# A change to a kernel

A Trainium2 kernel in raw Bass. Each change is traced through the code before it is run; then its result is given, and at the end why.

## The inputs

From the reference program:

~~~python
kernel_name = 'mk_metaformer_d2_conv_nchw128_r4_d44d09'
~~~

The reference program's inputs, by name, type and shape:

~~~text
x: float32 [8, 32, 24, 24]
L0_conv_W_trans: float32 [96, 32]
L0_ffn_gate_w: float32 [16, 32]
L0_ffn_gate_b: float32 [16]
L0_ffn_weight1: float32 [16, 33, 128]
L0_ffn_weight2: float32 [16, 129, 32]
L1_conv_Wconv: float32 [32, 32]
L1_conv_bconv: float32 [32]
L1_conv_Wa: float32 [81, 81]
L1_conv_ba: float32 [81]
L1_conv_Wb: float32 [81, 81]
L1_conv_bb: float32 [81]
L1_conv_Wc: float32 [81, 81]
L1_conv_bc: float32 [81]
L1_ffn_ffn_w1: float32 [33, 19, 32, 128]
L1_ffn_ffn_b1: float32 [33, 19, 128]
L1_ffn_ffn_w2: float32 [33, 19, 128, 32]
L1_ffn_ffn_b2: float32 [33, 19, 32]
L1_ffn_wq: float32 [33, 19, 32, 32]
L1_ffn_wk: float32 [33, 19, 32, 32]
L1_ffn_wv: float32 [33, 19, 32, 32]
L1_ffn_wo: float32 [33, 19, 32, 32]
L1_ffn_attn_mask: bool [33, 19]
L1_ffn_ffn_mask: bool [33, 19]
~~~

## The kernel

This version passes the check below. Parts that the changes do not touch are left out, as marked.

~~~python
from contextlib import ExitStack
import concourse.bass as bass
import numpy as np
from concourse import mybir
B, C, HH, WW = 8, 32, 24, 24
S = HH * WW
P = 128
TB = P // C
T = B // TB
HS = S // 2
HEADS, HD, NBR = 4, C // 4, 9
PW = WW + 2
QS = S // 4
TRI = 3
E_, H1, K_ = 16, 128, 8
SC_, NCH = 96, S // 96
FULL, TAIL = S // P, S % P
R, NP = 9, 3
R2, NPT = R * R, NP * NP
RV = HH // NP
V2 = RV * RV
BAND = NP * V2
GRP = P // NPT
NGRP = -(-B * C // GRP)
GW = GRP * NPT
ALL = NGRP - 1
END = B * C - ALL * GRP
GW_END = END * NPT
NB_, NOPS = 33, 19
MWORDS = -(-NB_ * NOPS // 4)
NONE = 4 * 1000
INV = 1.0 / R
_COLS = [("idn", P), ("cen", P), ("mean", T * 32), ("heads", T * P), ("hsum", T * 32), ("own", B), ("blk", GW), ("blk_end", GW_END),
# ... lines 34 to 38 left out
NCST = _o
# ... lines 40 to 42 left out
    def put(name, a):
        t[:a.shape[0], OFF[name][0]:OFF[name][0] + a.shape[1]] = a
# ... lines 45 to 69 left out
def row_table():
    return 4 * np.arange(NB_ * NOPS, dtype=np.float32)[None, :]
def metaformer(nc, x, L0_conv_W_trans, L0_ffn_gate_w, L0_ffn_gate_b, L0_ffn_weight1, L0_ffn_weight2,
# ... lines 73 to 76 left out
    ALU, ACT, AX = mybir.AluOpType, mybir.ActivationFunctionType, mybir.AxisListType
    ctx = ExitStack()
    with ctx:
        def sb(name, shape, dt=f32):
            return ctx.enter_context(nc.sbuf_tensor(name, shape, dt))
        def sem(name):
            return ctx.enter_context(nc.semaphore(name))
        cst = sb("cst", [P, NCST])
        def con(name, rows=P, first=0):
            return cst[first:first + rows, OFF[name][0]:OFF[name][1]]
        idn = con("idn")
        prods = sb("prods", [P, T, NBR + 1, S])
        x_in = prods[:, :, NBR, :]
        xs = [None] + [sb(f"x{i}", [P, T, S]) for i in (1, 2, 3)]
        sq = sb("sq", [P, T, S])
        xc = sb("xc", [P, T, S])
        std = sb("std", [P, QS])
        rstd = sb("rstd", [P, QS])
# ... lines 95 to 114 left out
        pick = sb("pick", [P, S])
# ... lines 116 to 121 left out
        pool_bd = sb("pool_bd", [P, TB, TB * B])
        ew1 = sb("ew1", [P, TB, H1])
        eb1 = sb("eb1", [E_, H1])
        ew2 = sb("ew2", [P, E_, C])
        eb2 = sb("eb2", [E_, C])
        hid_x = sb("hid_x", [H1, E_, 32])
        eout_bd = sb("eout_bd", [P, B, C])
        wa = sb("wa", [R2, V2 + 1])
        wb = sb("wb", [R2, V2 + 1])
        wc = sb("wc", [R2, V2 + 1])
# ... lines 132 to 152 left out
        both = sb("both", [1, NB_ * NOPS])
# ... lines 154 to 179 left out
        PS = ctx.enter_context(nc.psum_tensor("PS", [P, 8, 512], f32))
        x_ld = [sem(f"x_ld{i}") for i in range(3)]
        c0_in, c1_in, c2_in, gb_ld, w_ld, wconv_ld, ew_ld, mask_ld, out_st = (
            sem(n) for n in ("c0_in", "c1_in", "c2_in", "gb_ld", "w_ld", "wconv_ld", "ew_ld", "mask_ld", "out_st"))
# ... lines 184 to 187 left out
        xc_rdy, xc_copied, sq_rdy, var_rdy, std_rdy, rstd_rdy, rwide_rdy, y_rdy = (
            sem(n) for n in ("xc_rdy", "xc_copied", "sq_rdy", "var_rdy", "std_rdy", "rstd_rdy", "rwide_rdy", "y_rdy"))
# ... lines 190 to 194 left out
        x1_part, x1_half, x1_rdy, x2_rdy, x3_rdy = (
            sem(n) for n in ("x1_part", "x1_half", "x1_rdy", "x2_rdy", "x3_rdy"))
# ... lines 197 to 199 left out
        pick_rdy, pickT_done, pickT_rdy, pool_done, pool_dve, pool_act, hid_done, hid_rdy = (
            sem(n) for n in ("pick_rdy", "pickT_done", "pickT_rdy", "pool_done", "pool_dve", "pool_act", "hid_done",
                             "hid_rdy"))
        eo_done, eobd_rdy, scat_done = (sem(n) for n in ("eo_done", "eobd_rdy", "scat_done"))
        pT_done, xT_rdy, u_done, u_rdy, gram_done, gram_rdy, cval_rdy, yv_done, yv_rdy, back_done = (
            sem(n) for n in ("pT_done", "xT_rdy", "u_done", "u_rdy", "gram_done", "gram_rdy", "cval_rdy", "yv_done",
                             "yv_rdy", "back_done"))
# ... lines 207 to 209 left out
        fb1_ld, x3b_rdy, fw_free, f1_done, relu_rdy, z_done, fin_rdy = (
            sem(n) for n in ("fb1_ld", "x3b_rdy", "fw_free", "f1_done", "relu_rdy", "z_done", "fin_rdy"))
        waited = sem("waited")
        at_pe, at_dve, at_act = (sem(n) for n in ("at_pe", "at_dve", "at_act"))
        def half(t, first=0, step=2):
            return PS[:, first + step * t:first + step * t + 2, 0:HS]
        def quarters(a, t):
            return a[:, t, 0:S].rearrange("p (q s) -> p q s", q=4)
        def wide(t, first):
            return PS[:, first:first + 4, t * QS:(t + 1) * QS]
        def band_of(t, q):
            return cst[32 * q:32 * q + 32, OFF["heads"][0] + P * t:OFF["heads"][0] + P * (t + 1)]
        XB, VB = ((0, 2), (2, 0), (0, 2), (0, 2)), 4
        def cut(a, t):
            return a[:, t, 0:S].rearrange("p (g s) -> p g s", g=2)
        def patches(a, i):
            return a.rearrange("p (r i c j) -> p i j r c", r=RV, i=NP, c=RV)[:, i, :, :, :]
        def band(first, i):
            return PS[:, first + i // 2, (i % 2) * BAND:(i % 2 + 1) * BAND].rearrange("p (j r c) -> p j r c", j=NP, r=RV)
        def rows24(a):
            return a.rearrange("p g (r c) -> p g r c", c=WW)
        def inner(a, t):
            return a[:, t, 1:1 + HH, 1:1 + WW].rearrange("p (g r) c -> p g r c", g=2)
        QKV = [(0, 0, 0), (1, 0, 2), (0, 1, 4), (1, 1, 6), (2, 0, 0), (2, 1, 4)]
        Q_BANK = 0
        SCORE = (2, 3, 6)
        WT, WG = HS, HS + 96
        RING = ((0, 1), (4, 5), (6, 7))
        SUM_BANK = 7
        NDVE = 6
        GROUPS = T * NBR // TRI
        def ring(p):
            return RING[p % len(RING)]
        def taps(a, t, q, dy):
            v = a[:, t, 6 * q + dy:6 * q + dy + 6, 0:WW]
            return bass.AP(v.tensor, v.offset, [v.ap[0], [1, TRI], [PW, 6], [1, WW]])
        QUADS = [(g, min(4, NGRP - g)) for g in range(0, NGRP, 4)]
        GRAM_BANK = [0, 1, 2, 3, 4]
        CVAL_BANK = [5, 6, 7, 0, 1]
        YV_BANK = [5, 6, 7, 2, 3]
        BACK_BANK = [0, 4]
        PICK_BANK = (7, 0)
        PROB_BANK = 2
        HID_BANK = (0, 2, 6)
        PAIRS = -(-NPT // 2)
        APE_I, ADVE_I, AACT_I = 3, 7, 1
        APE_B, ADVE_B, AACT_B = 2 + NCH * APE_I, 3 + NCH * ADVE_I, NCH * AACT_I
        FW_DMAS = 16 * 2
        ADVE_R = 1 + B * ADVE_B
        def pool_src(j, e):
            a = PS[j * C:(j + 1) * C, 3, 0:T * E_ * TB].rearrange("c (t g e b) -> c e b g t", t=T, b=TB, e=TB)
            return a[:, e, j, :, :]
        def pool_dst(j, e):
            a = pool_bd[e * C:(e + 1) * C, :, :].rearrange("c g (e t b) -> c e b g t", e=TB, t=T)
            return a[:, e, j, :, :]
        def gate_cols(j):
            a = gate_bd[j * C:(j + 1) * C, 0, j:j + 1]
            return bass.AP(a.tensor, a.offset, [a.ap[0], [P + TB, T], [B, E_]])
        def hid_cells():
            a = hid_x[:, 0, 0:B]
            return bass.AP(a.tensor, a.offset, [a.ap[0], [TB * 32, TB], [32 + B, TB], [1, B]])
        def flat2(a):
            return a.rearrange("p (g s) -> p g s", g=2)
        x_sem = (None, x1_rdy, x2_rdy, x3_rdy)
        y_sem = (y_rdy, y_rdy, y_rdy, h_upd)
        def pair(i):
            return min(2, NPT - 2 * i)
        def runs(a, i):
            return a[:, 0:ALL * GW].rearrange("k (g q) -> k g q", q=GW)[:, :, 2 * i * GRP:(2 * i + pair(i)) * GRP]
        def by_patch(a, i):
            return a[:, 0:ALL * GW].rearrange("k (g p j) -> k p g j", g=ALL, p=NPT)[:, 2 * i:2 * i + pair(i), :, :]
        def tail(a, i):
            return a[:, ALL * GW + 2 * i * END:ALL * GW + (2 * i + pair(i)) * END]
        def gw_of(g):
            return GW if g < NGRP - 1 else GW_END
        def wait_for(eng, signal, value):
            eng.wait_ge(signal, value)
            if not isinstance(value, int):
                eng.sem_inc(waited, 1)
        def band_add(vec, t, i):
            px = slice(i * BAND, (i + 1) * BAND)
            return vec.tensor_tensor(patches(y[:, t, :], i), xs[3][:, t, px].rearrange("p (j r c) -> p j r c", j=NP, r=RV),
                                     h[:, t, px].rearrange("p (j r c) -> p j r c", j=NP, r=RV), ALU.add)
        def final_add(vec, t):
            for i in range(NP):
                last = band_add(vec, t, i)
            last.then_inc(fin_rdy, 1)
        block = ctx.enter_context(nc.Block())
        @block.sync
        def _(sp):
# ... lines 300 to 310 left out
            for i, (w, b) in enumerate(((L1_conv_Wa, L1_conv_ba), (L1_conv_Wb, L1_conv_bb), (L1_conv_Wc, L1_conv_bc))):
                dst = (wa, wb, wc)[i]
                sp.dma_start(dst[:, 0:V2].rearrange("o (r c) -> o r c", r=RV),
                             w.rearrange("o (r c) -> o r c", r=R)[:, 0:RV, 0:RV]).then_inc(wconv_ld, 16)
                sp.dma_start(dst[:, V2:V2 + 1], b.rearrange("(p o) -> p o", o=1)).then_inc(wconv_ld, 16)
            sp.dma_start(bc_rows[:, :].rearrange("k (b c) -> k b c", c=C),
                         L1_conv_bconv.partition_broadcast(V2).unsqueeze(1).to_broadcast([V2, B, C])).then_inc(wconv_ld, 16)
            for e in range(TB):
                sp.dma_start(ew1[e * C:(e + 1) * C, :, :],
                             L0_ffn_weight1[e::TB, 0:C, :].rearrange("g c h -> c g h")).then_inc(ew_ld, 16)
            sp.dma_start(eb1[:, :], L0_ffn_weight1[:, C, :]).then_inc(ew_ld, 16)
            sp.dma_start(ew2[:, :, :], L0_ffn_weight2[:, 0:H1, :].rearrange("e h c -> h e c")).then_inc(ew_ld, 16)
            sp.dma_start(eb2[:, :], L0_ffn_weight2[:, H1, :]).then_inc(ew_ld, 16)
            steps, cr, row_no = (sp.alloc_register(n) for n in ("sp_steps", "sp_code", "sp_row"))
            sp.reg_mov(steps, 0)
            sp.wait_ge(border0, 1)
# ... lines 327 to 332 left out
                def of_step(w):
                    if len(w.shape) == 4:
                        return w.rearrange("b o c d -> (b o) c d")[bass.ds(rw, 1), :, :].rearrange("o c d -> (o c) d")
                    return w.rearrange("b o c -> (b o) c")[bass.ds(rw, 1), :].rearrange("o c -> c o")
# ... lines 337 to 356 left out
        def _(pool):
# ... lines 358 to 389 left out
            def tap(n):
                return prods[:, n // NBR, n % NBR, :]
            def into(a, b):
                return nc.gpsimd.tensor_tensor(tap(a), tap(a), tap(b), ALU.add).then_inc(padd_rdy, 1)
# ... lines 394 to 408 left out
            into(15, 16)
            pool.wait_ge(padd_rdy, 8)
            pool.wait_ge(vadd_rdy, 1)
            done = 0
            for t, parts, full in ((0, (0, 2, 3, 6, 8), x1_half), (1, (9, 12, 14, 15), x1_rdy)):
                total = xs[1][:, t, :]
                nc.gpsimd.tensor_tensor(total, x_in[:, t, :], tap(parts[0]), ALU.add).then_inc(x1_part, 1)
                for n in parts[1:]:
                    done += 1
                    pool.wait_ge(x1_part, done)
                    last = nc.gpsimd.tensor_tensor(total, total, tap(n), ALU.add)
                    last.then_inc(*((x1_part, 1) if n != parts[-1] else (full, 1)))
            pool.wait_ge(mask_ld, 16 * 3)
            nc.gpsimd.tensor_copy(maskf[:, :, :], mask8[:, :, 0:NB_ * NOPS]).then_inc(code_st, 1)
            pool.wait_ge(code_st, 1)
            am, fm = maskf[:, 0, :], maskf[:, 1, :]
            nc.gpsimd.tensor_tensor(both[:, :], am, fm, ALU.mult)
            nc.gpsimd.tensor_tensor(anyf[:, :], am, fm, ALU.add).then_inc(code_st, 1)
            pool.wait_ge(code_st, 2)
            bits = code[:, :, :].rearrange("p b o -> p (b o)")
            nc.gpsimd.tensor_tensor(bits, anyf[:, :], am, ALU.add).then_inc(code_st, 1)
            pool.wait_ge(code_st, 3)
            nc.gpsimd.tensor_tensor(anyf[:, :], anyf[:, :], both[:, :], ALU.subtract).then_inc(code_st, 1)
            nc.gpsimd.tensor_tensor(bits, bits, rowc[:, :], ALU.add).then_inc(code_st, 1)
            pool.wait_ge(code_st, 5)
            nc.gpsimd.tensor_scalar(bits, bits, -float(NONE), None, ALU.add).then_inc(code_st, 1)
            pool.wait_ge(code_st, 6)
            nc.gpsimd.tensor_tensor(bits, bits, anyf[:, :], ALU.mult).then_inc(code_st, 1)
            pool.wait_ge(code_st, 7)
            nc.gpsimd.tensor_scalar(bits, bits, float(NONE), None, ALU.add).then_inc(code_st, 1)
            for t in range(T):
                pool.wait_ge(h_upd, t + 1)
                pool.wait_ge(x3_rdy, t + 1)
                final_add(nc.gpsimd, t)
        @block.tensor
        def _(pe):
            def keep_clock(n, bank):
                for i in range(n):
                    nc.tensor.matmul(PS[:, bank, 0:HS], sq[:, 0, 0:P], sq[:, 0, 0:HS], start=True, stop=True)
            def centre(i, src, t):
                for g in range(2):
                    pe.wait_ge(*((x_ld[(g, 2)[t]], 16) if i == 0 else (x_sem[i], t + 1)))
                    nc.tensor.matmul(PS[:, XB[i][t] + g, 0:HS], con("cen"), cut(src, t)[:, g, :],
                                     start=True, stop=True).then_inc(xc_rdy, 1)
            def variances(i):
                mean = con("mean").rearrange("p (t m) -> p t m", t=T)
                for t in range(T):
                    for q in range(4):
                        if q % 2 == 0:
                            pe.wait_ge(sq_rdy, 2 * (T * i + t) + q // 2 + 1)
                        last = nc.tensor.matmul(PS[32 * q:32 * q + 32, VB, 0:QS], mean[:, t, :], sq[:, t, q * QS:(q + 1) * QS],
                                                start=(t == 0), stop=(t == T - 1), skip_group_check=True)
                last.then_inc(var_rdy, 1)
                keep_clock(2, VB + 1)
            def widen(i):
                pe.wait_ge(rstd_rdy, i + 1)
                for t in range(T):
                    for q in range(4):
                        last = nc.tensor.matmul(PS[:, VB + q, t * QS:(t + 1) * QS], band_of(t, q), rstd[32 * q:32 * q + 32, :],
                                                start=True, stop=True, skip_group_check=True)
                last.then_inc(rwide_rdy, 1)
            def layernorm(i, src):
                for t in range(T):
                    centre(i, src, t)
                variances(i)
                widen(i)
# ... lines 475 to 487 left out
            def qkv_product(i):
                w, t, bank = QKV[i]
                pe.wait_ge(y_rdy, t + 1)
                if i == 0:
                    pe.wait_ge(wT_copied, 2)
                if i == 1:
                    pe.wait_ge(xc_copied, T)
                if i >= 4:
                    pe.wait_ge(prod_rdy, NDVE * (i - 3))
                for g in range(2):
                    last = nc.tensor.matmul(PS[:, bank + g, 0:HS], qkv_bd[:, w, :], cut(y, t)[:, g, :], start=True, stop=True)
                last.then_inc(qkv_done, 1)
# ... lines 500 to 525 left out
            def sums(m):
                pe.wait_ge(sexp_rdy, m + 1)
                for n in range(m * TRI, (m + 1) * TRI):
                    last = nc.tensor.matmul(PS[:, SUM_BANK, 0:QS], idn, att[:, n, :], start=(n == 0), stop=(n == NBR - 1),
                                            skip_group_check=True)
                if m == NBR // TRI - 1:
                    last.then_inc(ssum_rdy, 1)
            def add_in(t, src, first=False, last=False):
                for g in range(2):
                    done = nc.tensor.matmul(PS[:, XB[1][t] + g, 0:HS], con("cen"), src[:, g * HS:(g + 1) * HS],
                                            start=first, stop=last, skip_group_check=True)
                    if last:
                        done.then_inc(xc_rdy, 1)
            def add_tap(n, last=False):
                add_in(n // NBR, prods[:, n // NBR, n % NBR, :], last=last)
            def spreads(g):
                t, m = divmod(g, NBR // TRI)
                pe.wait_ge(*((norm_dve, 1) if m == 0 else (norm_pool, m)))
                for h in range(2):
                    if g >= 2 or g + h == 2:
                        pe.wait_ge(tap_rdy, 4 * g - 2)
                    for q in (2 * h, 2 * h + 1):
                        last = nc.tensor.matmul(PS[:, ring(2 * g + h)[q % 2], 0:TRI * QS], band_of(t, q),
                                                attn[32 * q:32 * q + 32, m * TRI:(m + 1) * TRI, :], start=True, stop=True)
                    last.then_inc(spread_rdy, 1)
# ... lines 551 to 613 left out
                                            pickT[0:w, c, :].rearrange("k (e t b) -> k t e b", t=T, b=TB)[:, t, :, :],
                                            start=(c == 0), stop=(c == FULL))
            last.then_inc(pool_done, 1)
            pe.wait_ge(ew_ld, 16 * 7)
            nc.tensor.matmul(PS[:, 0, 0:P], eb1[:, :], con("ebias", E_), start=True, stop=False, skip_group_check=True)
            keep_clock(1, 4)
            pe.wait_ge(pool_dve, 1)
            pe.wait_ge(pool_act, 1)
            for g in range(TB):
                last = nc.tensor.matmul(PS[:, 0, 32 * g:32 * g + 32], ew1[:, g, :], pool_bd[:, g, :],
                                        start=False, stop=(g == TB - 1), skip_group_check=True)
            last.then_inc(hid_done, 1)
            nc.tensor.matmul(PS[:, 1, 0:C], con("ebias", E_), eb2[:, :], start=True, stop=False, skip_group_check=True)
            keep_clock(1, 4)
            pe.wait_ge(hid_rdy, 1)
            for k in range(TB):
                for g in range(TB):
                    e = g * TB + k
                    last = nc.tensor.matmul(PS[32 * g:32 * g + 32, 1, 0:C], hid_x[:, e, :], ew2[:, e, :],
                                            start=False, stop=(k == TB - 1), skip_group_check=True)
            last.then_inc(eo_done, 1)
            keep_clock(1, 4)
            pe.wait_ge(eobd_rdy, 1)
            for t in range(T):
                for i in range(NP):
                    last = nc.tensor.matmul(band(4 + 2 * t, i), eout_bd[:, TB * t:TB * (t + 1), :].rearrange("p b c -> p (b c)"),
                                            patches(pick, i), start=True, stop=True)
                last.then_inc(scat_done, 1)
            layernorm(2, xs[2])
            def pixels_out(i):
                for t in range(T):
                    pe.wait_ge(y_rdy, 2 * T + t + 1)
                    for p in range(2 * i, min(2 * i + 2, NPT)):
                        last = nc.tensor.matmul(PS[0:V2, i, ((p % 2) * T + t) * P:((p % 2) * T + t + 1) * P],
                                                y[:, t, p * V2:(p + 1) * V2], conv_bd[:, :],
                                                start=True, stop=True, skip_group_check=True)
                last.then_inc(pT_done, 1)
            def mab_product(i):
                pe.wait_ge(xT_rdy, i + 1)
                n, bank = pair(i) * GRP * ALL, (5 + i) % 8
                nc.tensor.matmul(PS[:, bank, 0:n], mab[:, :], runs(xT, i), start=True, stop=True)
                nc.tensor.matmul(PS[:, bank, n:n + pair(i) * END], mab[:, :], tail(xT, i), start=True, stop=True).then_inc(u_done, 1)
            pixels_out(0)
            for i in range(1, PAIRS):
# ... lines 658 to 660 left out
            def cval_products(k):
                g0, n = QUADS[k]
                for i in range(n):
                    w = gw_of(g0 + i)
                    cols = slice((g0 + i) * GW, (g0 + i) * GW + w)
                    nc.tensor.matmul(PS[0:w, CVAL_BANK[k], i * V2:(i + 1) * V2], xT[:, cols], wcT[:, :], start=True, stop=True)
            def gram_products(k):
                g0, n = QUADS[k]
                for i in range(n):
                    w = gw_of(g0 + i)
                    cols = slice((g0 + i) * GW, (g0 + i) * GW + w)
                    last = nc.tensor.matmul(PS[0:w, GRAM_BANK[k], i * GW:i * GW + w], xT[:, cols], uT[:, cols], start=True, stop=True)
                last.then_inc(gram_done, 1)
            def gram_quad(k):
                cval_products(k)
                gram_products(k)
            def yv_quad(k):
                g0, n = QUADS[k]
                pe.wait_ge(gram_rdy, k + 1)
                pe.wait_ge(cval_rdy, k + 1)
                for i in range(n):
                    w = gw_of(g0 + i)
                    last = nc.tensor.matmul(PS[0:V2, YV_BANK[k], i * GW:i * GW + w], cval[0:w, g0 + i, :],
                                            gram[0:w, g0 + i, 0:w], start=True, stop=True)
                last.then_inc(yv_done, 1)
# ... lines 686 to 704 left out
            def first_token(h_, bank):
                nc.tensor.transpose(PS[0:1, bank, 0:C], h_[0:C, 0, 0:1], idn[0:C, 0:C]).then_inc(row_done, 1)
# ... lines 707 to 716 left out
            def second(t, nf):
                wait_for(pe, relu_rdy, nf * B + (t + 1) * TB)
                for i in range(NP):
                    for j in range(TB):
                        last = nc.tensor.matmul(PS[j * C:(j + 1) * C, 4 + 2 * t + i // 2, (i % 2) * BAND:(i % 2 + 1) * BAND], fw2[:, :],
                                                relu_h[:, t * TB + j, i * BAND:(i + 1) * BAND], start=True, stop=True,
                                                skip_group_check=True)
                last.then_inc(z_done, 1)
# ... lines 725 to 798 left out
        def _(act):
            act.dma_start(cst[:, 0:OFF["mean"][0]], consts[:, 0:OFF["mean"][0]]).then_inc(c0_in, 16)
            act.dma_start(x_in[:, 1, :], x[TB:B].rearrange("b c h w -> (b c) (h w)")).then_inc(x_ld[2], 16)
            def layernorm(i, eps):
                def squares(t):
                    for g in range(2):
                        act.wait_ge(xc_rdy, 2 * (T * i + t) + g + 1)
                        nc.scalar.activation(cut(sq, t)[:, g, :], PS[:, XB[i][t] + g, 0:HS], ACT.Square).then_inc(sq_rdy, 1)
                def keep(t):
                    nc.scalar.copy(cut(xc, t), half(0, XB[i][t])).then_inc(xc_copied, 1)
                squares(0)
                keep(0)
                squares(1)
                act.wait_ge(var_rdy, i + 1)
                nc.scalar.activation(std[:, :], PS[:, VB, 0:QS], ACT.Sqrt, bias=eps[:, :]).then_inc(std_rdy, 1)
                keep(1)
            def load_table(f):
                nc.scalar.activation(tab[:, :], tab[:, :], f)
# ... lines 817 to 821 left out
            def qkv_out(i):
                w, t, bank = QKV[i]
                act.wait_ge(qkv_done, i + 1)
                src = PS[:, bank:bank + 2, 0:HS]
                if w == 0:
                    nc.scalar.copy(cut(q_sb, t), src).then_inc(qkv_rdy, 1)
                else:
                    nc.scalar.copy(inner((kpad, vpad)[w - 1], t), rows24(src)).then_inc(qkv_rdy, 1)
# ... lines 830 to 851 left out
            for c in range(0, FULL + 1, 2):
                act.wait_ge(yT_done, c // 2 + 1)
                n, w = (2, P) if c < FULL else (1, TAIL)
                nc.scalar.copy(yT[0:w, c:c + n, :, :].rearrange("k c t p -> k (c t p)"), PS[0:w, 4 + c // 2, 0:n * T * P]).then_inc(yT_rdy, 1)
            load_table(ACT.Gelu)
            act.wait_ge(pool_done, 1)
# ... lines 858 to 863 left out
            nc.scalar.activation(hid_cells(), PS[:, 0, 0:P].rearrange("p (g e b) -> p g e b", g=TB, e=TB), ACT.Gelu).then_inc(hid_rdy, 1)
            load_table(ACT.Sqrt)
            layernorm(2, eps6)
            for i in range(PAIRS):
                act.wait_ge(u_done, i + 1)
                n, bank = pair(i) * GRP * ALL, (5 + i) % 8
                nc.scalar.copy(runs(uT, i), PS[:, bank, 0:n].rearrange("k (g q) -> k g q", g=ALL))
                nc.scalar.copy(tail(uT, i), PS[:, bank, n:n + pair(i) * END]).then_inc(u_rdy, 1)
            def cval_quad(k):
                g0, n = QUADS[k]
                act.wait_ge(gram_done, k + 1)
                full = n if g0 + n < NGRP else n - 1
                last = nc.scalar.copy(cval[:, g0:g0 + full, :],
                                      PS[0:GW, CVAL_BANK[k], 0:full * V2].rearrange("p (g c) -> p g c", c=V2))
                if full < n:
                    last = nc.scalar.copy(cval[0:GW_END, NGRP - 1, :], PS[0:GW_END, CVAL_BANK[k], full * V2:n * V2])
                last.then_inc(cval_rdy, 1)
            def yv_copy(k):
                g0, n = QUADS[k]
                act.wait_ge(yv_done, k + 1)
                full = n if g0 + n < NGRP else n - 1
                yv4 = yvT[:, :].rearrange("k (p b) -> k p b", p=NPT)
                last = nc.scalar.copy(yv4[:, :, g0 * GRP:(g0 + full) * GRP].rearrange("k p (g j) -> k g p j", j=GRP),
                                      PS[0:V2, YV_BANK[k], 0:full * GW].rearrange("k (g p j) -> k g p j", g=full, p=NPT))
                if full < n:
                    last = nc.scalar.copy(yv4[:, :, ALL * GRP:], PS[0:V2, YV_BANK[k], full * GW:full * GW + GW_END]
                                          .rearrange("k (p j) -> k p j", p=NPT))
                last.then_inc(yv_rdy, 1)
# ... lines 892 to 928 left out
        def _(dve):
# ... lines 930 to 935 left out
            def layernorm(i, dst):
                dve.wait_ge(std_rdy, i + 1)
                nc.vector.reciprocal(rstd[:, :], std[:, :]).then_inc(rstd_rdy, 1)
                if i == 0:
                    for j in range(TB):
                        rows = slice(j * C, (j + 1) * C)
                        nc.vector.tensor_copy(gate_cols(j), PS[0:C, 0, WG:WG + E_].unsqueeze(1).to_broadcast([C, T, E_]))
                        last = nc.vector.tensor_copy(conv_bd[rows, j * C:(j + 1) * C], PS[0:C, 0, WG + E_:WG + E_ + C])
                    last.then_inc(wT_copied, 1)
                dve.wait_ge(rwide_rdy, i + 1)
                for t in range(T):
                    dve.wait_ge(xc_copied, T * i + t + 1)
                    nc.vector.tensor_tensor(quarters(dst, t), wide(t, VB), quarters(xc, t), ALU.mult).then_inc(y_sem[i], 1)
            layernorm(0, y)
            for t in range(T):
                for n in range(NDVE):
# ... lines 952 to 954 left out
                    nc.vector.tensor_tensor(prods[:, t, n, :].rearrange("p (g r c) -> p g r c", g=2, c=WW),
                                            rows24(half(t, Q_BANK, 4)),
                                            kpad[:, t, dy:dy + HH, dx:dx + WW].rearrange("p (g r) c -> p g r c", g=2),
                                            ALU.mult).then_inc(prod_rdy, 1)
            dve.wait_ge(score_rdy, 2)
            nc.vector.tensor_reduce(smax2[:, 0, :], PS[:, SCORE[0]:SCORE[0] + 2, 0:TRI * QS].rearrange("p b (m s) -> p s b m", s=QS), AX.XY, ALU.max)
# ... lines 961 to 976 left out
            for g in range(GROUPS):
                t, m = divmod(g, NBR // TRI)
                for q in range(4):
                    if q % 2 == 0:
                        dve.wait_ge(spread_rdy, 2 * g + q // 2 + 1)
                    nc.vector.tensor_tensor(
                        prods[:, t, m * TRI:(m + 1) * TRI, q * QS:(q + 1) * QS].rearrange("p n (r c) -> p n r c", c=WW),
                        PS[:, ring(2 * g + q // 2)[q % 2], 0:TRI * QS].rearrange("p (n r c) -> p n r c", n=TRI, c=WW),
                        taps(vpad, t, q, m), ALU.mult).then_inc(tap_rdy, 1)
            dve.wait_ge(tap_rdy, 4 * GROUPS)
            nc.vector.tensor_tensor(prods[:, 1, 5, :], prods[:, 1, 5, :], prods[:, 1, 8, :], ALU.add).then_inc(vadd_rdy, 1)
            layernorm(1, y)
            dve.wait_ge(logit_rdy, 1)
            nc.vector.max(top8[:, :], logit[:, :]).then_inc(top_rdy, 1)
            dve.wait_ge(top_rdy, 1)
            nc.vector.tensor_scalar(ntop[:, :], top8[:, 0:1], -1.0, None, ALU.mult).then_inc(ntop_rdy, 1)
            nc.vector.match_replace(rest[:, :], top8[:, :], logit[:, :], -3e38).then_inc(rest_rdy, 1)
            dve.wait_ge(rest_rdy, 1)
# ... lines 995 to 999 left out
            nc.vector.scalar_tensor_tensor(flat2(pick[:, :]), half(0, PROB_BANK), prec[:, :], flat2(ismine[:, :]),
                                           ALU.mult, ALU.mult).then_inc(pick_rdy, 1)
            for i, (n, w) in enumerate(((FULL, P), (1, TAIL))):
                dve.wait_ge(pickT_done, i + 1)
# ... lines 1004 to 1009 left out
                    last = nc.vector.tensor_copy(pool_dst(j, e), pool_src(j, e))
            last.then_inc(pool_dve, 1)
            dve.wait_ge(eo_done, 1)
            nc.vector.tensor_tensor(eout_bd[:, :, :], PS[:, 1, 0:C].unsqueeze(1).to_broadcast([P, B, C]),
                                    con("own").unsqueeze(2).to_broadcast([P, B, C]), ALU.mult).then_inc(eobd_rdy, 1)
            dve.wait_ge(x1_half, 1)
            dve.wait_ge(x1_rdy, 1)
            for t in range(T):
                dve.wait_ge(scat_done, t + 1)
                for i in range(NP):
                    last = nc.vector.tensor_tensor(xs[2][:, t, i * BAND:(i + 1) * BAND].rearrange("p (j r c) -> p j r c", j=NP, r=RV),
                                                   band(4 + 2 * t, i), patches(xs[1][:, t, :], i), ALU.add)
                last.then_inc(x2_rdy, 1)
            layernorm(2, y)
            dve.wait_ge(wconv_ld, 16 * 7)
            dve.wait_ge(xT_ones, 3)
            for i in range(5):
                dve.wait_ge(pT_done, i + 1)
                n = pair(i)
                cells = PS[0:V2, i, 0:n * B * C].rearrange("k (p b) -> k p b", p=n)
                nc.vector.tensor_tensor(by_patch(xT[0:V2, :], i), cells[:, :, 0:ALL * GRP].rearrange("k p (g j) -> k p g j", j=GRP),
                                        bc_rows[:, 0:ALL * GRP].rearrange("k (g j) -> k g j", j=GRP).unsqueeze(1)
                                        .to_broadcast([V2, n, ALL, GRP]), ALU.add)
                nc.vector.tensor_tensor(tail(xT[0:V2, :], i).rearrange("k (p j) -> k p j", p=n), cells[:, :, ALL * GRP:],
                                        bc_rows[:, ALL * GRP:].unsqueeze(1).to_broadcast([V2, n, END]), ALU.add).then_inc(xT_rdy, 1)
            for k, (g0, n) in enumerate(QUADS):
                dve.wait_ge(gram_done, k + 1)
# ... lines 1037 to 1044 left out
                last.then_inc(gram_rdy, 1)
            for t in range(T):
                dve.wait_ge(back_done, t + 1)
                for b, n in ((0, 2 * BAND), (1, BAND)):
                    px = slice(2 * BAND * b, 2 * BAND * b + n)
                    last = nc.vector.tensor_tensor(xs[3][:, t, px], PS[:, BACK_BANK[t] + b, 0:n], xs[2][:, t, px], ALU.add)
                last.then_inc(x3_rdy, 1)
# ... lines 1052 to 1055 left out
            CTL = 6
            def choose(n, bank, add_tile0=False):
                base = n * CTL
                wait_for(dve, row_done, n + 1)
# ... lines 1060 to 1081 left out
            def strike_out(n):
                wait_for(dve, next_rdy, n + 1)
                nc.vector.tensor_scalar(late[:, :], con("istep", 1), nextf[:, :], float(NONE), ALU.is_le, ALU.mult).then_inc(late_rdy, 1)
                wait_for(dve, late_rdy, 2 * n + 1)
                nc.vector.tensor_tensor(code[:, :, :], code[:, :, :], late[:, :].unsqueeze(2).to_broadcast([1, NB_, NOPS]),
                                        ALU.add).then_inc(late_rdy, 1)
                wait_for(dve, late_rdy, 2 * n + 2)
# ... lines 1089 to 1166 left out
def kernel(**inputs):
# ... lines 1168 to 1171 left out
    for name, a in inputs.items():
# ... lines 1173 to 1178 left out
        args[name] = nc.dram_tensor("in_" + name, a.shape, mybir.dt.from_np(a.dtype), kind="ExternalInput").ap()
    arrays["consts"] = constant_table()
    args["consts"] = nc.dram_tensor("consts", (P, NCST), mybir.dt.float32, kind="ExternalInput").ap()
    arrays["row_codes"] = row_table()
    args["row_codes"] = nc.dram_tensor("row_codes", (1, NB_ * NOPS), mybir.dt.float32, kind="ExternalInput").ap()
    args["out"] = nc.dram_tensor("result", (B, C, HH, WW), mybir.dt.float32, kind="ExternalOutput").ap()
# ... lines 1185 to 1187 left out
~~~

## The check

Each version is built for the chip and then run in the instruction-level simulator with its race detector on. The run must end, and the outputs must be finite and agree with the reference within bounds. A version can fail by a data race, a semaphore race, a deadlock, NaN or inf, wrong values, a read of memory that it has not written, or a refusal by the build. The simulator fills memory that was never written with NaN and refuses most reads of bytes that still belong to an earlier tile.

## Change 1, to the kernel above

~~~diff
--- before.py
+++ after.py
@@ -122,10 +122,12 @@
         pool_bd = sb("pool_bd", [P, TB, TB * B])
         ew1 = sb("ew1", [P, TB, H1])
         eb1 = sb("eb1", [E_, H1])
-        ew2 = sb("ew2", [P, E_, C])
-        eb2 = sb("eb2", [E_, C])
+        ew2 = sb("ew2", [P, E_, 2, C])
+        eb2 = sb("eb2", [E_, 2, C])
+        ew2_sum = sb("ew2_sum", [P, E_])
+        eb2_sum = sb("eb2_sum", [E_, 1])
         hid_x = sb("hid_x", [H1, E_, 32])
-        eout_bd = sb("eout_bd", [P, B, C])
+        eout_bd = sb("eout_bd", [P, 2, B, C])
         wa = sb("wa", [R2, V2 + 1])
         wb = sb("wb", [R2, V2 + 1])
         wc = sb("wc", [R2, V2 + 1])
@@ -200,7 +202,8 @@
         pick_rdy, pickT_done, pickT_rdy, pool_done, pool_dve, pool_act, hid_done, hid_rdy = (
             sem(n) for n in ("pick_rdy", "pickT_done", "pickT_rdy", "pool_done", "pool_dve", "pool_act", "hid_done",
                              "hid_rdy"))
-        eo_done, eobd_rdy, scat_done = (sem(n) for n in ("eo_done", "eobd_rdy", "scat_done"))
+        eo_done, eobd_rdy, scat_done, ewc_sum, ewc_rdy, scat_copied = (
+            sem(n) for n in ("eo_done", "eobd_rdy", "scat_done", "ewc_sum", "ewc_rdy", "scat_copied"))
         pT_done, xT_rdy, u_done, u_rdy, gram_done, gram_rdy, cval_rdy, yv_done, yv_rdy, back_done = (
             sem(n) for n in ("pT_done", "xT_rdy", "u_done", "u_rdy", "gram_done", "gram_rdy", "cval_rdy", "yv_done",
                              "yv_rdy", "back_done"))
@@ -219,13 +222,17 @@
             return PS[:, first:first + 4, t * QS:(t + 1) * QS]
         def band_of(t, q):
             return cst[32 * q:32 * q + 32, OFF["heads"][0] + P * t:OFF["heads"][0] + P * (t + 1)]
-        XB, VB = ((0, 2), (2, 0), (0, 2), (0, 2)), 4
+        XB, VB = ((0, 2), (2, 0), (4, 6), (0, 2)), (4, 4, 0, 4)
         def cut(a, t):
             return a[:, t, 0:S].rearrange("p (g s) -> p g s", g=2)
         def patches(a, i):
             return a.rearrange("p (r i c j) -> p i j r c", r=RV, i=NP, c=RV)[:, i, :, :, :]
         def band(first, i):
             return PS[:, first + i // 2, (i % 2) * BAND:(i % 2 + 1) * BAND].rearrange("p (j r c) -> p j r c", j=NP, r=RV)
+        def piece(i, t, g):
+            if i != 2:
+                return PS[:, XB[i][t] + g, 0:HS], slice(g * HS, (g + 1) * HS)
+            return PS[:, XB[i][t] + g, 0:(2 - g) * BAND], slice(2 * g * BAND, (2 + g) * BAND)
         def rows24(a):
             return a.rearrange("p g (r c) -> p g r c", c=WW)
         def inner(a, t):
@@ -319,8 +326,8 @@
                 sp.dma_start(ew1[e * C:(e + 1) * C, :, :],
                              L0_ffn_weight1[e::TB, 0:C, :].rearrange("g c h -> c g h")).then_inc(ew_ld, 16)
             sp.dma_start(eb1[:, :], L0_ffn_weight1[:, C, :]).then_inc(ew_ld, 16)
-            sp.dma_start(ew2[:, :, :], L0_ffn_weight2[:, 0:H1, :].rearrange("e h c -> h e c")).then_inc(ew_ld, 16)
-            sp.dma_start(eb2[:, :], L0_ffn_weight2[:, H1, :]).then_inc(ew_ld, 16)
+            sp.dma_start(ew2[:, :, 0, :], L0_ffn_weight2[:, 0:H1, :].rearrange("e h c -> h e c")).then_inc(ew_ld, 16)
+            sp.dma_start(eb2[:, 0, :], L0_ffn_weight2[:, H1, :]).then_inc(ew_ld, 16)
             steps, cr, row_no = (sp.alloc_register(n) for n in ("sp_steps", "sp_code", "sp_row"))
             sp.reg_mov(steps, 0)
             sp.wait_ge(border0, 1)
@@ -418,6 +425,15 @@
                     pool.wait_ge(x1_part, done)
                     last = nc.gpsimd.tensor_tensor(total, total, tap(n), ALU.add)
                     last.then_inc(*((x1_part, 1) if n != parts[-1] else (full, 1)))
+            def x2_sum():
+                pool.wait_ge(x1_half, 1)
+                pool.wait_ge(x1_rdy, 1)
+                for t in range(T):
+                    pool.wait_ge(scat_copied, t + 1)
+                    for i in range(NP):
+                        px = xs[2][:, t, i * BAND:(i + 1) * BAND].rearrange("p (j r c) -> p j r c", j=NP, r=RV)
+                        last = nc.gpsimd.tensor_tensor(px, px, patches(xs[1][:, t, :], i), ALU.add)
+                    last.then_inc(x2_rdy, 1)
             pool.wait_ge(mask_ld, 16 * 3)
             nc.gpsimd.tensor_copy(maskf[:, :, :], mask8[:, :, 0:NB_ * NOPS]).then_inc(code_st, 1)
             pool.wait_ge(code_st, 1)
@@ -436,6 +452,7 @@
             nc.gpsimd.tensor_tensor(bits, bits, anyf[:, :], ALU.mult).then_inc(code_st, 1)
             pool.wait_ge(code_st, 7)
             nc.gpsimd.tensor_scalar(bits, bits, float(NONE), None, ALU.add).then_inc(code_st, 1)
+            x2_sum()
             for t in range(T):
                 pool.wait_ge(h_upd, t + 1)
                 pool.wait_ge(x3_rdy, t + 1)
@@ -456,15 +473,16 @@
                     for q in range(4):
                         if q % 2 == 0:
                             pe.wait_ge(sq_rdy, 2 * (T * i + t) + q // 2 + 1)
-                        last = nc.tensor.matmul(PS[32 * q:32 * q + 32, VB, 0:QS], mean[:, t, :], sq[:, t, q * QS:(q + 1) * QS],
+                        last = nc.tensor.matmul(PS[32 * q:32 * q + 32, VB[i], 0:QS], mean[:, t, :], sq[:, t, q * QS:(q + 1) * QS],
                                                 start=(t == 0), stop=(t == T - 1), skip_group_check=True)
                 last.then_inc(var_rdy, 1)
-                keep_clock(2, VB + 1)
+                if i != 2:
+                    keep_clock(2, VB[i] + 1)
             def widen(i):
                 pe.wait_ge(rstd_rdy, i + 1)
                 for t in range(T):
                     for q in range(4):
-                        last = nc.tensor.matmul(PS[:, VB + q, t * QS:(t + 1) * QS], band_of(t, q), rstd[32 * q:32 * q + 32, :],
+                        last = nc.tensor.matmul(PS[:, VB[i] + q, t * QS:(t + 1) * QS], band_of(t, q), rstd[32 * q:32 * q + 32, :],
                                                 start=True, stop=True, skip_group_check=True)
                 last.then_inc(rwide_rdy, 1)
             def layernorm(i, src):
@@ -614,32 +632,49 @@
                                             pickT[0:w, c, :].rearrange("k (e t b) -> k t e b", t=T, b=TB)[:, t, :, :],
                                             start=(c == 0), stop=(c == FULL))
             last.then_inc(pool_done, 1)
+            def preload(t):
+                for i in range(NP):
+                    nc.tensor.matmul(band(XB[2][t], i), idn, patches(xc[:, t, :], i), start=True, stop=False,
+                                     skip_group_check=True)
+            def scatter(t, kind):
+                for i in range(NP):
+                    last = nc.tensor.matmul(band(XB[2][t], i), eout_bd[:, kind, TB * t:TB * (t + 1), :].rearrange("p b c -> p (b c)"),
+                                            patches(pick, i), start=(kind == 0), stop=True, skip_group_check=True)
+                    if kind == 1 and i > 0:
+                        last.then_inc(xc_rdy, 1)
+                if kind == 0:
+                    last.then_inc(scat_done, 1)
             pe.wait_ge(ew_ld, 16 * 7)
             nc.tensor.matmul(PS[:, 0, 0:P], eb1[:, :], con("ebias", E_), start=True, stop=False, skip_group_check=True)
-            keep_clock(1, 4)
+            preload(0)
             pe.wait_ge(pool_dve, 1)
             pe.wait_ge(pool_act, 1)
             for g in range(TB):
                 last = nc.tensor.matmul(PS[:, 0, 32 * g:32 * g + 32], ew1[:, g, :], pool_bd[:, g, :],
                                         start=False, stop=(g == TB - 1), skip_group_check=True)
             last.then_inc(hid_done, 1)
-            nc.tensor.matmul(PS[:, 1, 0:C], con("ebias", E_), eb2[:, :], start=True, stop=False, skip_group_check=True)
-            keep_clock(1, 4)
+            pe.wait_ge(ewc_rdy, 2)
+            nc.tensor.matmul(PS[:, 1, 0:2 * C], con("ebias", E_), eb2[:, :, :].rearrange("e k c -> e (k c)"), start=True, stop=False,
+                             skip_group_check=True)
+            preload(1)
             pe.wait_ge(hid_rdy, 1)
             for k in range(TB):
                 for g in range(TB):
                     e = g * TB + k
-                    last = nc.tensor.matmul(PS[32 * g:32 * g + 32, 1, 0:C], hid_x[:, e, :], ew2[:, e, :],
+                    last = nc.tensor.matmul(PS[32 * g:32 * g + 32, 1, 0:2 * C], hid_x[:, e, :], ew2[:, e, :, :].rearrange("h k c -> h (k c)"),
                                             start=False, stop=(k == TB - 1), skip_group_check=True)
             last.then_inc(eo_done, 1)
-            keep_clock(1, 4)
+            keep_clock(1, 2)
             pe.wait_ge(eobd_rdy, 1)
-            for t in range(T):
-                for i in range(NP):
-                    last = nc.tensor.matmul(band(4 + 2 * t, i), eout_bd[:, TB * t:TB * (t + 1), :].rearrange("p b c -> p (b c)"),
-                                            patches(pick, i), start=True, stop=True)
-                last.then_inc(scat_done, 1)
-            layernorm(2, xs[2])
+            scatter(0, 1)
+            scatter(1, 1)
+            variances(2)
+            pe.wait_ge(eobd_rdy, 2)
+            pe.wait_ge(xc_copied, 2 * T + 1)
+            scatter(0, 0)
+            widen(2)
+            pe.wait_ge(xc_copied, 2 * T + 2)
+            scatter(1, 0)
             def pixels_out(i):
                 for t in range(T):
                     pe.wait_ge(y_rdy, 2 * T + t + 1)
@@ -650,6 +685,8 @@
                 last.then_inc(pT_done, 1)
             def mab_product(i):
                 pe.wait_ge(xT_rdy, i + 1)
+                if i == 0:
+                    pe.wait_ge(scat_copied, T)
                 n, bank = pair(i) * GRP * ALL, (5 + i) % 8
                 nc.tensor.matmul(PS[:, bank, 0:n], mab[:, :], runs(xT, i), start=True, stop=True)
                 nc.tensor.matmul(PS[:, bank, n:n + pair(i) * END], mab[:, :], tail(xT, i), start=True, stop=True).then_inc(u_done, 1)
@@ -803,14 +840,21 @@
                 def squares(t):
                     for g in range(2):
                         act.wait_ge(xc_rdy, 2 * (T * i + t) + g + 1)
-                        nc.scalar.activation(cut(sq, t)[:, g, :], PS[:, XB[i][t] + g, 0:HS], ACT.Square).then_inc(sq_rdy, 1)
+                        src, px = piece(i, t, g)
+                        nc.scalar.activation(sq[:, t, px], src, ACT.Square).then_inc(sq_rdy, 1)
                 def keep(t):
-                    nc.scalar.copy(cut(xc, t), half(0, XB[i][t])).then_inc(xc_copied, 1)
+                    if i != 2:
+                        last = nc.scalar.copy(cut(xc, t), half(0, XB[i][t]))
+                    else:
+                        for g in range(2):
+                            src, px = piece(i, t, g)
+                            last = nc.scalar.copy(xc[:, t, px], src)
+                    last.then_inc(xc_copied, 1)
                 squares(0)
                 keep(0)
                 squares(1)
                 act.wait_ge(var_rdy, i + 1)
-                nc.scalar.activation(std[:, :], PS[:, VB, 0:QS], ACT.Sqrt, bias=eps[:, :]).then_inc(std_rdy, 1)
+                nc.scalar.activation(std[:, :], PS[:, VB[i], 0:QS], ACT.Sqrt, bias=eps[:, :]).then_inc(std_rdy, 1)
                 keep(1)
             def load_table(f):
                 nc.scalar.activation(tab[:, :], tab[:, :], f)
@@ -864,6 +908,12 @@
             nc.scalar.activation(hid_cells(), PS[:, 0, 0:P].rearrange("p (g e b) -> p g e b", g=TB, e=TB), ACT.Gelu).then_inc(hid_rdy, 1)
             load_table(ACT.Sqrt)
             layernorm(2, eps6)
+            for t in range(T):
+                act.wait_ge(scat_done, t + 1)
+                for g in range(2):
+                    src, px = piece(2, t, g)
+                    last = nc.scalar.copy(xs[2][:, t, px], src)
+                last.then_inc(scat_copied, 1)
             for i in range(PAIRS):
                 act.wait_ge(u_done, i + 1)
                 n, bank = pair(i) * GRP * ALL, (5 + i) % 8
@@ -945,7 +995,7 @@
                 dve.wait_ge(rwide_rdy, i + 1)
                 for t in range(T):
                     dve.wait_ge(xc_copied, T * i + t + 1)
-                    nc.vector.tensor_tensor(quarters(dst, t), wide(t, VB), quarters(xc, t), ALU.mult).then_inc(y_sem[i], 1)
+                    nc.vector.tensor_tensor(quarters(dst, t), wide(t, VB[i]), quarters(xc, t), ALU.mult).then_inc(y_sem[i], 1)
             layernorm(0, y)
             for t in range(T):
                 for n in range(NDVE):
@@ -986,6 +1036,13 @@
             dve.wait_ge(tap_rdy, 4 * GROUPS)
             nc.vector.tensor_tensor(prods[:, 1, 5, :], prods[:, 1, 5, :], prods[:, 1, 8, :], ALU.add).then_inc(vadd_rdy, 1)
             layernorm(1, y)
+            dve.wait_ge(ew_ld, 16 * 7)
+            for w, total, rows in ((ew2[:, :, :, :], ew2_sum, P), (eb2[:, :, :].unsqueeze(1), eb2_sum, E_)):
+                nc.vector.tensor_reduce(total[:, :], w[:, :, 0, :], AX.X, ALU.add).then_inc(ewc_sum, 1)
+            dve.wait_ge(ewc_sum, 2)
+            for w, total, rows in ((ew2[:, :, :, :], ew2_sum, P), (eb2[:, :, :].unsqueeze(1), eb2_sum, E_)):
+                nc.vector.scalar_tensor_tensor(w[:, :, 1, :], total[:, :].unsqueeze(2).to_broadcast([rows, total.shape[1], C]), -1.0 / C,
+                                               w[:, :, 0, :], ALU.mult, ALU.add).then_inc(ewc_rdy, 1)
             dve.wait_ge(logit_rdy, 1)
             nc.vector.max(top8[:, :], logit[:, :]).then_inc(top_rdy, 1)
             dve.wait_ge(top_rdy, 1)
@@ -1010,16 +1067,9 @@
                     last = nc.vector.tensor_copy(pool_dst(j, e), pool_src(j, e))
             last.then_inc(pool_dve, 1)
             dve.wait_ge(eo_done, 1)
-            nc.vector.tensor_tensor(eout_bd[:, :, :], PS[:, 1, 0:C].unsqueeze(1).to_broadcast([P, B, C]),
-                                    con("own").unsqueeze(2).to_broadcast([P, B, C]), ALU.mult).then_inc(eobd_rdy, 1)
-            dve.wait_ge(x1_half, 1)
-            dve.wait_ge(x1_rdy, 1)
-            for t in range(T):
-                dve.wait_ge(scat_done, t + 1)
-                for i in range(NP):
-                    last = nc.vector.tensor_tensor(xs[2][:, t, i * BAND:(i + 1) * BAND].rearrange("p (j r c) -> p j r c", j=NP, r=RV),
-                                                   band(4 + 2 * t, i), patches(xs[1][:, t, :], i), ALU.add)
-                last.then_inc(x2_rdy, 1)
+            for kind in (1, 0):
+                nc.vector.tensor_tensor(eout_bd[:, kind, :, :], PS[:, 1, kind * C:(kind + 1) * C].unsqueeze(1).to_broadcast([P, B, C]),
+                                        con("own").unsqueeze(2).to_broadcast([P, B, C]), ALU.mult).then_inc(eobd_rdy, 1)
             layernorm(2, y)
             dve.wait_ge(wconv_ld, 16 * 7)
             dve.wait_ge(xT_ones, 3)
@@ -1045,6 +1095,7 @@
                 last.then_inc(gram_rdy, 1)
             for t in range(T):
                 dve.wait_ge(back_done, t + 1)
+                dve.wait_ge(x2_rdy, t + 1)
                 for b, n in ((0, 2 * BAND), (1, BAND)):
                     px = slice(2 * BAND * b, 2 * BAND * b + n)
                     last = nc.vector.tensor_tensor(xs[3][:, t, px], PS[:, BACK_BANK[t] + b, 0:n], xs[2][:, t, px], ALU.add)
~~~

### Trace

1. The hunks in order.
- Buffers: `ew2` becomes [P,16,2,32], `eb2` [16,2,32], `eout_bd` [P,2,8,32]; `ew2_sum` and `eb2_sum` are new.
- Semaphores `ewc_sum`, `ewc_rdy`, `scat_copied` are new.
- `XB[2]` moves to (4,6), `VB` becomes (4,4,0,4); `piece` is new.
- sync: the two weight DMAs write index 0 of the new axis.
- Pool: `x2_sum` adds x1 into `xs[2]` and increments `x2_rdy`.
- PE: variances and widen use `VB[i]`; keep_clock is skipped for i=2; `preload` and `scatter` replace centring; `mab_product(0)` waits `scat_copied`.
- ACT: squares and keep use `piece`; banks 4-7 are copied to `xs[2]`.
- DVE: wide reads `VB[i]`; the weight means are subtracted; `eout_bd` gets two kinds; the x2 add goes; an `x2_rdy` wait is added before x3.

2. Space and shapes. Per partition `ew2` grows by 2048 B, `eout_bd` by 1024 B, `eb2` by 128 B, and the sums take 64+4 B before padding: about 3.2 KiB. The whole total cannot be formed from the printed lines.
The reduction reads [P,16,32] and writes [P,16]; for `eb2` it is [16,1,32] to [16,1]. The operands are all SBUF. `PS[:, 1, 0:2 * C]` is 64 fp32, inside bank 1. Legal.

3. Who writes the weights before they are read? Four `ew1` DMAs plus `eb1`, `ew2`, `eb2` make seven increments, and `dve.wait_ge(ew_ld, 16 * 7)` needs all 112. The second pass waits `ewc_sum` 2, and PE waits `ewc_rdy` 2 before reading `eb2`, with `ew2` read later. Closed.

4. Is `xc` the right data for `preload`? Layernorm 1 leaves centred x1 there in natural order, and `patches` permutes it. PE's own wait for that is partly left out, but the pool products use `yT`, which is made from y, and y follows `xc_copied` on DVE. The preload comes behind `pool_done` on PE. No race shows.

5. Banks under `preload`. `band(4, i)` gives bank 4 columns 0:192 and 192:384, then bank 5 columns 0:192; t=1 gives banks 6 and 7. Earlier users: yT in 4, 5, 6 and pickT in 7, both consumed before `pool_done`. No conflict in access is visible.

6. Do the accumulation bits survive? `preload` issues `start=True, stop=False` for i=0 on columns 0:192 of bank 4, then `start=True` again for i=1 on columns 192:384 of the same bank. The Trainium skill's PSUM page states that a first matmul clears the bits of the whole 2 KiB bank over the quadrants it writes. Columns 0:192 therefore hold data with clear bits. Then `scatter(0, 1)` has `start=(kind == 0)`, which is False: i=0 overwrites those 192 columns, while i=1 and i=2 add. Band 0 loses centred x1. The same happens in bank 6. The result is finite but wrong.

7. Semaphore counts for layernorm 2. `scatter(t, 1)` increments `xc_rdy` at i=1 and i=2, so 9, 10, 11, 12; squares wait 2*(4+t)+g+1 = 9 to 12. At i=1 both bands of bank 4 are written, which matches piece g=0 with 384 columns; g=1 takes 192 columns from bank 5. Variances wait `sq_rdy` 9 to 12; quarters 0 and 1 lie in 0:288, inside the first 384. `std_rdy`, `var_rdy` stay one per layer. The counts match.

8. Deadlock? ACT runs squares(0), keep(0), squares(1), waits `var_rdy` 3, writes std, then keep(1). PE runs variances, waits `eobd_rdy` 2 and `xc_copied` 5, then widen on `rstd_rdy` 3, then `xc_copied` 6. Each is produced without needing a later PE item. Pool waits `scat_copied` 1 and 2, which ACT gives after keep(1); DVE's x3 then waits `x2_rdy`. No cycle.

9. Reuse of banks 0 to 3 before widen. Bank 0: Gelu's read is behind `hid_rdy`, and Sqrt's read is behind `rstd_rdy`. Bank 1: DVE's two reads are behind `eobd_rdy` 2. Bank 2: `keep_clock(1, 2)` follows the pick read through the pickT waits. Bank 3: `pool_dve` and `pool_act`. Ordered.

10. Reuse after widen. DVE reads `wide(t, VB[2])`, now `PS[:, 0:4, t*144:(t+1)*144]`, and increments `y_rdy` to 5 after t=0 and 6 after t=1. `pixels_out(0)` at t=0 only does `pe.wait_ge(y_rdy, 2 * T + t + 1)`, that is 5. It writes `PS[0:V2, 0, ...]`: p=0 gives columns 0:128, p=1 gives (2+0)*128 = 256:384.
DVE's t=1 product reads bank 0 columns 144:288 on all 128 partitions, and its end is `y_rdy` 6. Columns 256:288 on partitions 0:64 are common to the two.

11. Does another wait close that? Between widen and this matmul PE waits `xc_copied` 6, an ACT increment after keep(1), which says nothing of the DVE product of t=1. `scatter(1, 0)` adds time only. The `scat_copied` wait is in `mab_product`, behind `pixels_out(0)`. With the old `VB` of 4 the wide operand sat in banks 4-7 while bank 0 was free, so the wait of 5 sufficed. Now nothing orders the write with the read. The PSUM page also warns that a TensorE write and a VectorE read in one bank and quadrant at once collide, even at disjoint columns, so p=0 can collide too.

12. Remaining places. Bank 4 for `pixels_out(4)` needs ACT's copy finished; `mab_product(0)` waits `scat_copied`, though the interleaving at lines 658-660 is left out. `scatter(0, 0)` waits `xc_copied` 5, and the squares are covered by `sq_rdy` in variances. `xs[2]` is written by ACT, then added to by Pool behind `scat_copied`, then read by DVE behind `x2_rdy`. All hold.

13. Weighing. Two faults stand: the lost preload of band 0, seen in output values, and the unordered write of bank 0 during DVE's read of the widened rstd. The wrong values follow on every schedule, but are compared only at the end. The missing order is also there on every schedule, and the race detector meets it during the run, at the first `pixels_out(0)`. The forecast is a data race, with wrong values behind it.

Verdict before the run: it fails with a data race (chance of passing: 3 in 100).

### Result

The version failed with a data race.

~~~text
PsumBankConflict: PSUM bank conflict (core 0): PE WRITE(PS) and the earlier DVE READ(PS) both use PSUM bank 0, partitions 0-31, and nothing orders them: the earlier instruction is DVE instruction #88 and engine PE is only synchronized with DVE instructions through #87.
Prior Instruction I-1520 : DVE TensorTensor wait:S[xc_copied]>=6 out=[dt.float32@y_set+576:[[1152, 128], [1, 576]]] in=[dt.float32@PS_set+144:[[4096, 128], [512, 4], [1, 144]], dt.float32@xc_set+576:[[1152, 128], [1, 576]]] op=AluOpType.mult  update:S[y_rdy]++1
Current Instruction I-663 :  PE Matmult wait:S[y_rdy]>=5 out=[dt.float32@PS_set:[[4096, 64], [1, 128]]] in=[dt.float32@conv_bd_set:[[128, 128], [1, 128]], dt.float32@y_set:[[1152, 128], [1, 64]]] start_tensor_calc=True stop_tensor_calc=True tile_size=(128, 64) tile_position=(0, 0) 
~~~

## Trying a fix

Steps 10 and 11 found it: Matmult I-663 waits y_rdy>=5, while DVE's I-1520, instruction #88, reads bank 0 and increments y_rdy afterwards. PE must wait for 6 before bank 0. Step 6's clearing `start=True` in `preload` also needs one start per bank.

~~~diff
--- before.py
+++ after.py
@@ -635,5 +635,5 @@
             def preload(t):
                 for i in range(NP):
-                    nc.tensor.matmul(band(XB[2][t], i), idn, patches(xc[:, t, :], i), start=True, stop=False,
+                    nc.tensor.matmul(band(XB[2][t], i), idn, patches(xc[:, t, :], i), start=(i % 2 == 0), stop=False,
                                      skip_group_check=True)
             def scatter(t, kind):
@@ -678,5 +678,5 @@
             def pixels_out(i):
                 for t in range(T):
-                    pe.wait_ge(y_rdy, 2 * T + t + 1)
+                    pe.wait_ge(y_rdy, 3 * T)
                     for p in range(2 * i, min(2 * i + 2, NPT)):
                         last = nc.tensor.matmul(PS[0:V2, i, ((p % 2) * T + t) * P:((p % 2) * T + t + 1) * P],
~~~

The printed `y_rdy` increments reach 6 over three layernorms, so the new wait is reachable and puts both wide reads before banks 0 to 3 are reused. Band 1 now finds clear bits and overwrites, leaving band 0's bits set for the centred scatter. No space or count changes. The main remaining risk is the left-out interleaving before `pixels_out(4)`, or a reader of banks 4 to 7 in left-out lines. Chance of passing: 85 in 100.

The patched version failed with a data race.

~~~text
RaceCondition: Single-core race (core 0)
WRITE(prods) without proper synchronization with prior op READ(prods) which is Pool instruction #38, but this WRITE is only synchronized with Pool instructions through #37.
Prior Instruction I-213 :  PL TensorTensor wait:S[vadd_rdy]>=1 out=[dt.float32@x1_set:[[1152, 128], [1, 576]]] in=[dt.float32@prods_set+5184:[[11520, 128], [1, 576]], dt.float32@prods_set:[[11520, 128], [1, 576]]] op=AluOpType.add  update:S[x1_part]++1
Current Instruction I-1177 : ACT TensorCopy wait:S[u_done]>=1 out=[dt.float32@prods_set:[[11520, 128], [126, 18], [1, 28]]] in=[dt.float32@PS_set+2560:[[4096, 128], [1, 504]]] 
~~~

### A second try, on top of the first

The bank conflict is gone; another fault it hid now shows. ACT's I-1177, behind u_done>=1, is the `runs(uT, i)` copy, and its output lies in prods_set, so `uT` shares `prods`, likely by a left-out line. Pool's I-213, instruction #38, is the first x1 sum and reads prods at offsets 5184 and 0; ACT is synchronized only through #37. Before the change DVE waited `x1_half` and `x1_rdy` ahead of layernorm 2, so `y_rdy`, PE's products and `u_done` all carried that order. The change moved both waits into Pool's `x2_sum`, which orders no other engine in time. A repair must put the sums' reads of these bytes before the writes that reuse them. Restoring the two waits on DVE, before `layernorm(2, y)`, also covers writes by DVE and PE's followers.

~~~diff
--- before.py
+++ after.py
@@ -1071,4 +1071,6 @@
                 nc.vector.tensor_tensor(eout_bd[:, kind, :, :], PS[:, 1, kind * C:(kind + 1) * C].unsqueeze(1).to_broadcast([P, B, C]),
                                         con("own").unsqueeze(2).to_broadcast([P, B, C]), ALU.mult).then_inc(eobd_rdy, 1)
+            dve.wait_ge(x1_half, 1)
+            dve.wait_ge(x1_rdy, 1)
             layernorm(2, y)
             dve.wait_ge(wconv_ld, 16 * 7)
~~~

Pool raises `x1_half` and `x1_rdy` at the last sum of each tile, needing only `padd_rdy` and `vadd_rdy`, which precede this place, so no cycle arises. `y_rdy` 5 then carries the finished reads of `prods` to PE and, through `u_done`, to ACT. The remaining risk is another left-out overlap, such as a buffer over `xs[1]`, which Pool now reads later than DVE once did, and the untested values. Chance of passing: 77 in 100.

The patched version passed the check.

The run confirms the three patched places together, none alone; the patched version was not run on a chip. It cures the faults. It gives up the overlap of `pixels_out(0)` at t=0 with DVE's second product and restores two waits on DVE, though layernorm 2's printed lines touch no `prods`. The second forecast's "needing only" is false: the sums also wait `x1_part`. Both tries named risks in left-out lines. The overlap of `uT` with `prods` is shown by the message, which puts the output of that copy in `prods_set`; only the left-out line that places it there is inferred.

## Why change 1 failed

Two orders decide the races. First, TensorE and VectorE must be ordered per bank and quadrant, whatever the columns; this is the rule of the Trainium skill's PSUM page. Before the change `VB = 4` kept the widened operand in banks 4-7, away from bank 0.

Second, a buffer that shares memory may be written only after the last read of the older contents, on whatever engine. The x2 add on DVE had brought that order with it: its waits for `x1_half` and `x1_rdy` stood ahead of layernorm 2. Moved to Pool, they reach DVE only through `x2_rdy`, at x3, after `xT` and `uT` are written.

A chip could be harmed by the first (not run): the page records a hardware error and wrong reads when such a pair overlaps in time, and the p=1 write to columns 256:384 can destroy rstd in 256:288 before DVE reads it.

The trace in hindsight. Steps 10 and 11 decided the first race, with the p=0 collision named although its columns 0:128 miss 144:288. Recounted and right: `xc_rdy` 9 to 12, 112 for `ew_ld`, about 3.2 KiB of growth, columns 256:288.

The trace did not look for the second race, so step 13's "Two faults stand" counts one too few. Step 1 records that the x2 add goes from DVE, but no step asks what else its two waits had ordered; the shared memory of `uT` and `prods` shows only in the message of the first try.

No run tested the fault of step 6 alone. The patched version does not have it: `start=(i % 2 == 0)` keeps the second preload from clearing the bits of bank 4 or 6.

Steps 4, 5, 9 and 12 rested partly on left-out lines, which steps 4 and 12 say of themselves.

To carry over. When a change moves a PSUM operand to other banks, list each later writer of those banks and check that its wait covers the last read there, not the read of the first tile. Compare by bank and quadrant even where columns differ. When work moves to another engine with its waits, ask what later work on the old engine those waits had ordered too, reuse of a shared buffer included.
